# A change to a kernel

A Trainium2 kernel in Tile. Each change is traced through the code before it is run; then its result is given, and at the end why.

## The inputs

The reference program's inputs, by name, type and shape:

~~~text
x: float32 [16, 128, 1024]
ctx_4096: float32 [16, 128, 1024]
g_xattn: float32 [1]
g_ffn: float32 [1]
L0_xattn_Wq: float32 [1024, 1024]
L0_xattn_Wk: float32 [1024, 256]
L0_xattn_Wv: float32 [1024, 256]
L0_xattn_Wo: float32 [1024, 1024]
L0_ffn_W_gate: float32 [2752, 1024]
L0_ffn_W_up: float32 [2752, 1024]
L0_ffn_W_down: float32 [1024, 2752]
~~~

## The kernel

This version passes the check below.

~~~python
import math
from contextlib import ExitStack
import concourse.bass as bass
import concourse.tile as tile
from concourse import bass_isa, mybir
from concourse._compat import with_exitstack
from concourse.bass import ts
from concourse.masks import make_identity
F32 = mybir.dt.float32
F32R = mybir.dt.float32r
AF = mybir.ActivationFunctionType
ALU = mybir.AluOpType
PSUM = bass.MemoryType.PSUM
DRAM = bass.MemoryType.DRAM
P = 128
NTOK = 2048
D = 1024
KT = D // P
FF = 2752
NFT = 22
HALF = FF - 21 * P
KV = 8
G = 4
HD = 32
TB = 512
NBLK = NTOK // TB
BPB = TB // P
EPS = 1e-5
SCALE = 1.0 / math.sqrt(HD)
CHUNKS = (range(0, 6), range(6, 12), range(12, 18), range(18, 22))
@with_exitstack
def flamingo_kernel(ctx: ExitStack, tc: tile.TileContext, x, ctxt, gx, gf, wqkv, wo, wgu, wd, out):
    nc = tc.nc
    def pool(name, side=None, space=None):
        kw = {"name": name, "bufs": 1}
        if side:
            kw["side"] = side
        if space:
            kw["space"] = space
        return tc.tile_pool(**kw)
    cst = ctx.enter_context(pool("cst", "left"))
    dr = ctx.enter_context(pool("dr", None, DRAM))
    psA = ctx.enter_context(pool("psA", None, PSUM))
    ap = ctx.enter_context(pool("ap", "left"))
    ident = cst.tile([P, P], F32, name="ident")
    make_identity(nc, ident)
    mhalf = cst.tile([P, 1], F32, name="mhalf")
    nc.gpsimd.memset(mhalf, -0.5)
    ones = cst.tile([P, KV], F32, name="ones")
    nc.gpsimd.memset(ones, 1.0)
    zeros = cst.tile([P, KV], F32, name="zeros")
    nc.gpsimd.memset(zeros, 0.0)
    gate = cst.tile([P, 2], F32, name="gate")
    nc.sync.dma_start(gate[:, 0:1], gx.partition_broadcast(P))
    nc.sync.dma_start(gate[:, 1:2], gf.partition_broadcast(P))
    tg = cst.tile([P, 2], F32, name="tg")
    nc.scalar.activation(tg, gate, AF.Tanh)
    qhd, qld, khd, kld, vd, x1d, xhd, xld = ([None] * NBLK for _ in range(8))
    for t in range(NBLK):
        qhd[t] = dr.tile([D, TB], F32, name=f"qhd{t}")
        qld[t] = dr.tile([D, TB], F32, name=f"qld{t}")
        khd[t] = dr.tile([KV * HD, TB], F32, name=f"khd{t}")
        kld[t] = dr.tile([KV * HD, TB], F32, name=f"kld{t}")
        vd[t] = dr.tile([TB, KV * 66], F32, name=f"vd{t}")
        x1d[t] = dr.tile([TB, D], F32, name=f"x1d{t}")
        xhd[t] = dr.tile([P, KT, TB], F32, name=f"xhd{t}")
        xld[t] = dr.tile([P, KT, TB], F32, name=f"xld{t}")
    def f32(a):
        return a.bitcast(F32)
    def split(h, l, src):
        nc.scalar.copy(h, src)
        nc.vector.tensor_tensor(l, src, f32(h), ALU.subtract)
    def mm3(ps, lh, ll, rh, rl, first, last):
        nc.tensor.matmul(ps, lh, rh, start=first, stop=False)
        nc.tensor.matmul(ps, lh, rl, start=False, stop=False)
        nc.tensor.matmul(ps, ll, rh, start=False, stop=last)
    def layernorm(sp, xt, xn):
        st = sp.tile([P, 2, 6], F32, name="bst", tag="bst", bufs=2)
        for i in range(2):
            nc.vector.bn_stats(st[:, i, :], xt[:, ts(i, 512)])
        mv = sp.tile([P, 2], F32, name="mv", tag="mv", bufs=2)
        nc.vector.bn_aggr(mv, st)
        ve = sp.tile([P, 1], F32, name="ve", tag="ve", bufs=2)
        nc.vector.tensor_scalar(ve, mv[:, 1:2], EPS, None, ALU.add)
        rs = sp.tile([P, 1], F32, name="rs", tag="rs", bufs=2)
        nc.gpsimd.tensor_tensor(rs, ve, mhalf, ALU.pow)
        nc.vector.tensor_scalar(xn, xt, mv[:, 0:1], rs, ALU.subtract, ALU.mult)
    def weight(sp, src, pre="w", bufs=2):
        raw = sp.tile([P, D], F32, name=pre + "raw", tag=pre + "raw", bufs=bufs)
        wh = sp.tile([P, D], F32R, name=pre + "h", tag=pre + "h", bufs=bufs)
        wl = sp.tile([P, D], F32R, name=pre + "l", tag=pre + "l", bufs=bufs)
        (nc.scalar if pre == "w" else nc.sync).dma_start(raw, src)
        split(wh, wl, raw)
        return wh, wl
    def project(pp, t):
        ah = pp.tile([P, KT, TB], F32R, name="ah", tag="ah", bufs=2)
        al = pp.tile([P, KT, TB], F32R, name="al", tag="al", bufs=2)
        for k in range(KT):
            raw = pp.tile([P, TB], F32, name="craw", tag="craw", bufs=3)
            nc.sync.dma_start(raw, ctxt[ts(k, P), ts(t, TB)])
            split(ah[:, k, :], al[:, k, :], raw)
        for f in range(2):
            wh, wl = weight(pp, wqkv[8 + f])
            ps = psA.tile([P, TB], F32, name="mm", tag="mm", bufs=4)
            for k in range(KT):
                mm3(ps, wh[:, ts(k, P)], wl[:, ts(k, P)], ah[:, k, :], al[:, k, :], k == 0, k == KT - 1)
            eh = pp.tile([P, TB], F32R, name="eh", tag="eh", bufs=2)
            el = pp.tile([P, TB], F32R, name="el", tag="el", bufs=2)
            split(eh, el, ps)
            nc.sync.dma_start(khd[t][ts(f, P), :], f32(eh))
            nc.sync.dma_start(kld[t][ts(f, P), :], f32(el))
        wv = [weight(pp, wqkv[10 + i]) for i in range(2)]
        for b in range(BPB):
            ps = psA.tile([P, TB], F32, name="mm", tag="mm", bufs=4)
            for k in range(KT):
                wh, wl = wv[k // 4]
                s = ts(k % 4, 256)
                mm3(ps[:, :256], ah[:, k, ts(b, P)], al[:, k, ts(b, P)], wh[:, s], wl[:, s], k == 0, k == KT - 1)
            vt = pp.tile([P, KV, 66], F32R, name="vt", tag="vt", bufs=2)
            pv = ps[:, :256].rearrange("p (h d) -> p h d", d=HD)
            nc.scalar.copy(vt[:, :, 0:HD], pv)
            nc.vector.tensor_copy(vt[:, :, HD : HD + 1], ones.unsqueeze(2))
            nc.vector.tensor_copy(vt[:, :, 2 * HD + 1 :], zeros.unsqueeze(2))
            nc.vector.tensor_tensor(vt[:, :, HD + 1 : 2 * HD + 1], pv, f32(vt[:, :, 0:HD]), ALU.subtract)
            nc.sync.dma_start(vd[t][ts(b, P), :], f32(vt).rearrange("p h d -> p (h d)"))
        ah = pp.tile([P, KT, TB], F32R, name="ah", tag="ah", bufs=2)
        al = pp.tile([P, KT, TB], F32R, name="al", tag="al", bufs=2)
        for b in range(BPB):
            xt = pp.tile([P, D], F32, name="xt", tag="xt", bufs=2)
            nc.sync.dma_start(xt, x[ts(t * BPB + b, P), :])
            layernorm(pp, xt, xt)
            for q in range(2):
                pt = psA.tile([P, 4, P], F32, name="ao", tag="ao", bufs=2)
                for i in range(4):
                    nc.tensor.transpose(pt[:, i, :], xt[:, ts(4 * q + i, P)], ident)
                s = (slice(None), slice(4 * q, 4 * q + 4), ts(b, P))
                split(ah[s], al[s], pt)
        for f in range(8):
            wh, wl = weight(pp, wqkv[f])
            ps = psA.tile([P, TB], F32, name="mm", tag="mm", bufs=4)
            for k in range(KT):
                mm3(ps, wh[:, ts(k, P)], wl[:, ts(k, P)], ah[:, k, :], al[:, k, :], k == 0, k == KT - 1)
            eh = pp.tile([P, TB], F32R, name="eh", tag="eh", bufs=2)
            el = pp.tile([P, TB], F32R, name="el", tag="el", bufs=2)
            split(eh, el, ps)
            nc.sync.dma_start(qhd[t][ts(f, P), :], f32(eh))
            nc.sync.dma_start(qld[t][ts(f, P), :], f32(el))
    def attend(wp, t):
        for b2 in range(BPB // 2):
            oh = ap.tile([P, KV, 2, P], F32R, name="oh", tag="oh")
            ol = ap.tile([P, KV, 2, P], F32R, name="ol", tag="ol")
            for bi in range(2):
                b = 2 * b2 + bi
                bt = ts(b, P)
                ks = ap.tile([96, KV, P], F32R, name="ks", tag="ks")
                kv_view = [a[t].rearrange("(h d) t -> d h t", d=HD)[:, :, bt] for a in (khd, kld)]
                nc.sync.dma_start(f32(ks[0:32]), kv_view[0])
                nc.sync.dma_start(f32(ks[32:64]), kv_view[1])
                nc.sync.dma_start(f32(ks[64:96]), kv_view[0])
                vt = ap.tile([P, KV, 66], F32R, name="vta", tag="vta", bufs=2)
                nc.sync.dma_start(f32(vt).rearrange("p h d -> p (h d)"), vd[t][bt, :])
                sums = ap.tile([P, 32], F32, name="sums", tag="sums")
                oraw = ap.tile([P, KV, P], F32, name="big", tag="big", bufs=2)
                for c in range(KV // 2):
                    qs = ap.tile([96, 2 * G, P], F32R, name="qs", tag="qs", bufs=2)
                    qv = [a[t].rearrange("(h d) t -> d h t", d=HD)[:, ts(c, 2 * G), bt] for a in (qhd, qld)]
                    nc.sync.dma_start(f32(qs[0:32]), qv[0])
                    nc.sync.dma_start(f32(qs[32:64]), qv[0])
                    nc.sync.dma_start(f32(qs[64:96]), qv[1])
                    dt_ = ap.tile([P, 2, TB], F32, name="dt", tag="dt", bufs=2)
                    for j in range(2):
                        ps = psA.tile([P, TB], F32, name="sc", tag="sc", bufs=1)
                        nc.tensor.matmul(ps, ks[:, 2 * c + j, :], qs[:, ts(j, G), :], start=True, stop=True)
                        ss = dt_[:, j, :]
                        nc.scalar.copy(ss, ps)
                        mx = ap.tile([P, TB], F32, name="mx", tag="mx", bufs=2)
                        nc.gpsimd.partition_all_reduce(mx, ss, P, bass_isa.ReduceOp.max)
                        nc.vector.tensor_tensor(ss, ss, mx, ALU.subtract)
                    nc.scalar.activation(dt_, dt_, AF.Exp, scale=SCALE)
                    ph = ap.tile([P, 2, TB], F32R, name="ph", tag="ph")
                    pl = ap.tile([P, 2, TB], F32R, name="pl", tag="pl")
                    split(ph, pl, dt_)
                    os_ = ap.tile([33, 2, TB], F32, name="os", tag="os", bufs=2)
                    for j in range(2):
                        po = psA.tile([P, TB], F32, name="av", tag="av", bufs=1)
                        h = 2 * c + j
                        nc.tensor.matmul(po[:33], vt[:, h, 0:33], ph[:, j, :], start=True, stop=False)
                        nc.tensor.matmul(po[:33], vt[:, h, 0:33], pl[:, j, :], start=False, stop=False)
                        nc.tensor.matmul(po[:33], vt[:, h, 33:66], ph[:, j, :], start=False, stop=True)
                        nc.scalar.copy(os_[:, j, :], po[:33])
                    for g in range(G):
                        nc.sync.dma_start(oraw[ts(g, HD), ts(c, 2), :], os_[0:32, :, ts(g, P)])
                    nc.sync.dma_start(sums[ts(c, 32), :], os_[32:33, :, :])
                rc = ap.tile([P, 32], F32, name="rc", tag="rc")
                nc.vector.reciprocal(rc, sums)
                rd = dr.tile([KV, G, P], F32, name="rd", tag="rd", bufs=2)
                nc.sync.dma_start(rd.rearrange("h g (a b) -> (h g a) b", b=32), rc)
                rr = ap.tile([P, KV, P], F32, name="big", tag="big", bufs=2)
                for g in range(G):
                    nc.sync.dma_start(rr[ts(g, HD)], rd[:, g, :].partition_broadcast(HD))
                nc.vector.tensor_tensor(oraw, oraw, rr, ALU.mult)
                split(oh[:, :, bi, :], ol[:, :, bi, :], oraw)
            x1 = [ap.tile([P, D], F32, name="x1", tag="x1", bufs=2) for _ in range(2)]
            for bi in range(2):
                nc.sync.dma_start(x1[bi], x[ts(t * BPB + 2 * b2 + bi, P), :])
            for dh in range(2):
                acc = [psA.tile([P, TB], F32, name="ao", tag="ao", bufs=2) for _ in range(2)]
                for u in range(4):
                    wh, wl = weight(ap, wo[2 * u : 2 * u + 2, :, ts(dh, TB)].rearrange("u p d -> p u d"), "wo", 1)
                    for i in range(2):
                        kv = 2 * u + i
                        for bi in range(2):
                            mm3(acc[bi], oh[:, kv, bi, :], ol[:, kv, bi, :], wh[:, ts(i, TB)], wl[:, ts(i, TB)], kv == 0, kv == KV - 1)
                for bi in range(2):
                    s = x1[bi][:, ts(dh, TB)]
                    nc.vector.scalar_tensor_tensor(s, acc[bi], tg[:, 0:1], s, ALU.mult, ALU.add)
            for bi in range(2):
                b = 2 * b2 + bi
                nc.sync.dma_start(x1d[t][ts(b, P), :], x1[bi])
                xn = ap.tile([P, D], F32, name="big", tag="big", bufs=2)
                layernorm(ap, x1[bi], xn)
                for q in range(2):
                    pt = psA.tile([P, 4, P], F32, name="ao", tag="ao", bufs=2)
                    for i in range(4):
                        nc.tensor.transpose(pt[:, i, :], xn[:, ts(4 * q + i, P)], ident)
                    eh = ap.tile([P, 4, P], F32R, name="e2h", tag="e2h")
                    el = ap.tile([P, 4, P], F32R, name="e2l", tag="e2l")
                    split(eh, el, pt)
                    nc.sync.dma_start(xhd[t][:, ts(q, 4), ts(b, P)], f32(eh))
                    nc.sync.dma_start(xld[t][:, ts(q, 4), ts(b, P)], f32(el))
    def feed(fp, t):
        ah = fp.tile([P, KT, TB], F32R, name="fh", tag="fh")
        al = fp.tile([P, KT, TB], F32R, name="fl", tag="fl")
        for q in range(2):
            nc.sync.dma_start(f32(ah[:, ts(q, 4), :]), xhd[t][:, ts(q, 4), :])
            nc.sync.dma_start(f32(al[:, ts(q, 4), :]), xld[t][:, ts(q, 4), :])
        yr = fp.tile([P, BPB, D], F32, name="yr", tag="yr")
        nc.sync.dma_start(yr, x1d[t].rearrange("(b p) d -> p b d", p=P))
        def proj(unit):
            wh, wl = weight(fp, wgu[unit])
            ps = psA.tile([P, TB], F32, name="mm", tag="mm", bufs=4)
            for k in range(KT):
                mm3(ps, wh[:, ts(k, P)], wl[:, ts(k, P)], ah[:, k, :], al[:, k, :], k == 0, k == KT - 1)
            return ps
        for ci, chunk in enumerate(CHUNKS):
            hs = {}
            for f in chunk:
                n = P if f < 21 else HALF
                sg = fp.tile([P, TB], F32, name="sg", tag="sg", bufs=2)
                hh = fp.tile([P, TB], F32R, name="hh", tag="hh", bufs=7)
                hl = fp.tile([P, TB], F32R, name="hl", tag="hl", bufs=7)
                pg = proj(2 * f)
                nc.scalar.activation(sg[:n], pg[:n], AF.Silu)
                if f < 21:
                    pu = proj(2 * f + 1)
                    nc.vector.tensor_tensor(sg, pu, sg, ALU.mult)
                    split(hh, hl, sg)
                else:
                    up = fp.tile([P, TB], F32, name="up", tag="up")
                    nc.scalar.copy(up[:n], pg[n:])
                    nc.vector.tensor_tensor(sg[:n], up[:n], sg[:n], ALU.mult)
                    split(hh[:n], hl[:n], sg[:n])
                    nc.vector.tensor_copy(hh[n:], f32(hl[:n]))
                hs[f] = hh, hl
            fs = list(chunk)
            for dh in range(2):
                acc = [psA.tile([P, TB], F32, name="mm", tag="mm", bufs=4) for _ in range(BPB)]
                for u in range(0, len(fs), 2):
                    raw = fp.tile([P, D], F32, name="wraw", tag="wraw", bufs=2)
                    wh = fp.tile([P, D], F32R, name="wh", tag="wh", bufs=2)
                    wl = fp.tile([P, D], F32R, name="wl", tag="wl", bufs=2)
                    if fs[u + 1] < 21:
                        nc.scalar.dma_start(
                            raw.rearrange("p (u d) -> p u d", u=2),
                            wd[ts(fs[u] // 2, 2 * P), ts(dh, TB)].rearrange("(u p) d -> p u d", p=P),
                        )
                    else:
                        nc.scalar.dma_start(raw[:, :TB], wd[ts(fs[u], P), ts(dh, TB)])
                        for z in range(2):
                            nc.scalar.dma_start(raw[ts(z, HALF), TB:], wd[21 * P :, ts(dh, TB)])
                    split(wh, wl, raw)
                    for i in range(2):
                        f = fs[u + i]
                        hh, hl = hs[f]
                        first, last = u + i == 0, u + i == len(fs) - 1
                        s = ts(i, TB)
                        for b in range(BPB):
                            if f < 21:
                                mm3(acc[b], hh[:, ts(b, P)], hl[:, ts(b, P)], wh[:, s], wl[:, s], first, last)
                            else:
                                nc.tensor.matmul(acc[b], hh[:, ts(b, P)], wh[:, s], start=first, stop=False)
                                nc.tensor.matmul(acc[b], hh[:HALF, ts(b, P)], wl[:HALF, s], start=False, stop=last)
                for b in range(BPB):
                    s = yr[:, b, ts(dh, TB)]
                    nc.vector.scalar_tensor_tensor(s, acc[b], tg[:, 1:2], s, ALU.mult, ALU.add)
                    if ci == len(CHUNKS) - 1:
                        nc.sync.dma_start(out[ts(t * BPB + b, P), ts(dh, TB)], s)
    with pool("pp", "right") as pp:
        project(pp, 0)
        attend(pp, 0)
        for t in range(1, NBLK):
            project(pp, t)
    with pool("fp", "right") as fp:
        for t in range(NBLK):
            if t + 1 < NBLK:
                attend(fp, t + 1)
            feed(fp, t)
def kernel(**inputs):
    import numpy as np
    import concourse.bacc as bacc
    from concourse.bass_utils import run_bass_kernel_spmd as run
    c = np.ascontiguousarray
    w = {k[3:]: np.asarray(v) for k, v in inputs.items() if k.startswith("L0_")}
    def units(a):
        return c(a.reshape(KT, P, -1, P).transpose(2, 1, 0, 3).reshape(-1, P, D))
    g, u = w["ffn_W_gate"].T, w["ffn_W_up"].T
    n = 21 * P
    gu = np.empty((43, P, D), np.float32)
    gu[0:42:2] = units(c(g[:, :n]))
    gu[1:42:2] = units(c(u[:, :n]))
    gu[42:] = units(np.concatenate([g[:, n:], u[:, n:]], axis=1))
    wv = w["xattn_Wv"].reshape(2, 4, P, 256).transpose(0, 2, 1, 3).reshape(2, P, D)
    arrays = {
        "in_x": c(np.asarray(inputs["x"]).reshape(NTOK, D)),
        "in_ctxt": c(np.asarray(inputs["ctx_4096"]).reshape(NTOK, D).T),
        "in_gx": c(np.asarray(inputs["g_xattn"]).reshape(1)),
        "in_gf": c(np.asarray(inputs["g_ffn"]).reshape(1)),
        "in_wqkv": np.concatenate([units(w["xattn_Wq"]), units(w["xattn_Wk"]), wv]),
        "in_wo": c(w["xattn_Wo"].reshape(KV, P, D)),
        "in_wgu": gu,
        "in_wd": c(w["ffn_W_down"].T),
    }
    nc = bacc.Bacc("TRN2", target_bir_lowering=False, num_devices=1)
    args = [nc.dram_tensor(k, a.shape, mybir.dt.from_np(a.dtype), kind="ExternalInput").ap() for k, a in arrays.items()]
    args.append(nc.dram_tensor("out_x", (NTOK, D), F32, kind="ExternalOutput").ap())
    with tile.TileContext(nc) as tc:
        flamingo_kernel(tc, *args)
    r = run(nc, [arrays], core_ids=[0])
    return r.results[0]["out_x"].reshape(16, P, D)
~~~

## The check

Each version is built for the chip and then run in the instruction-level simulator with its race detector on. The run must end, and the outputs must be finite and agree with the reference within bounds. A version can fail by a data race, a semaphore race, a deadlock, NaN or inf, wrong values, a read of memory that it has not written, or a refusal by the build. The simulator fills memory that was never written with NaN and refuses most reads of bytes that still belong to an earlier tile. Tile gives a tile its slot at its first write; tiles of one tag take their slots in the order in which the code first writes them, while other ready work may be reordered; a deadlock over slots is found when the kernel is built.

## Change 1, to the kernel above

~~~diff
--- before.py
+++ after.py
@@ -23,9 +23,12 @@
 G = 4
 HD = 32
 TB = 512
+VW = 3 * HD
 NBLK = NTOK // TB
 BPB = TB // P
 EPS = 1e-5
+PACE = 1.0
+EB = 1
 SCALE = 1.0 / math.sqrt(HD)
 CHUNKS = (range(0, 6), range(6, 12), range(12, 18), range(18, 22))
 @with_exitstack
@@ -42,26 +45,24 @@
     dr = ctx.enter_context(pool("dr", None, DRAM))
     psA = ctx.enter_context(pool("psA", None, PSUM))
     ap = ctx.enter_context(pool("ap", "left"))
+    sh = ctx.enter_context(pool("sh", "right"))
     ident = cst.tile([P, P], F32, name="ident")
     make_identity(nc, ident)
     mhalf = cst.tile([P, 1], F32, name="mhalf")
     nc.gpsimd.memset(mhalf, -0.5)
-    ones = cst.tile([P, KV], F32, name="ones")
+    ones = cst.tile([P, 1], F32, name="ones")
     nc.gpsimd.memset(ones, 1.0)
-    zeros = cst.tile([P, KV], F32, name="zeros")
-    nc.gpsimd.memset(zeros, 0.0)
     gate = cst.tile([P, 2], F32, name="gate")
     nc.sync.dma_start(gate[:, 0:1], gx.partition_broadcast(P))
     nc.sync.dma_start(gate[:, 1:2], gf.partition_broadcast(P))
     tg = cst.tile([P, 2], F32, name="tg")
     nc.scalar.activation(tg, gate, AF.Tanh)
-    qhd, qld, khd, kld, vd, x1d, xhd, xld = ([None] * NBLK for _ in range(8))
+    qd, kd, vd, od, x1d, xhd, xld = ([None] * NBLK for _ in range(7))
     for t in range(NBLK):
-        qhd[t] = dr.tile([D, TB], F32, name=f"qhd{t}")
-        qld[t] = dr.tile([D, TB], F32, name=f"qld{t}")
-        khd[t] = dr.tile([KV * HD, TB], F32, name=f"khd{t}")
-        kld[t] = dr.tile([KV * HD, TB], F32, name=f"kld{t}")
-        vd[t] = dr.tile([TB, KV * 66], F32, name=f"vd{t}")
+        qd[t] = dr.tile([KV // 2, 2, HD, 2 * G, TB], F32, name=f"qd{t}")
+        kd[t] = dr.tile([2, HD, KV, TB], F32, name=f"kd{t}")
+        od[t] = dr.tile([BPB, KV // 2, 2, P, 2 * P], F32, name=f"od{t}")
+        vd[t] = dr.tile([TB, KV * VW], F32, name=f"vd{t}")
         x1d[t] = dr.tile([TB, D], F32, name=f"x1d{t}")
         xhd[t] = dr.tile([P, KT, TB], F32, name=f"xhd{t}")
         xld[t] = dr.tile([P, KT, TB], F32, name=f"xld{t}")
@@ -74,7 +75,7 @@
         nc.tensor.matmul(ps, lh, rh, start=first, stop=False)
         nc.tensor.matmul(ps, lh, rl, start=False, stop=False)
         nc.tensor.matmul(ps, ll, rh, start=False, stop=last)
-    def layernorm(sp, xt, xn):
+    def layernorm(sp, xt, xn, eng):
         st = sp.tile([P, 2, 6], F32, name="bst", tag="bst", bufs=2)
         for i in range(2):
             nc.vector.bn_stats(st[:, i, :], xt[:, ts(i, 512)])
@@ -84,161 +85,191 @@
         nc.vector.tensor_scalar(ve, mv[:, 1:2], EPS, None, ALU.add)
         rs = sp.tile([P, 1], F32, name="rs", tag="rs", bufs=2)
         nc.gpsimd.tensor_tensor(rs, ve, mhalf, ALU.pow)
-        nc.vector.tensor_scalar(xn, xt, mv[:, 0:1], rs, ALU.subtract, ALU.mult)
-    def weight(sp, src, pre="w", bufs=2):
-        raw = sp.tile([P, D], F32, name=pre + "raw", tag=pre + "raw", bufs=bufs)
-        wh = sp.tile([P, D], F32R, name=pre + "h", tag=pre + "h", bufs=bufs)
-        wl = sp.tile([P, D], F32R, name=pre + "l", tag=pre + "l", bufs=bufs)
-        (nc.scalar if pre == "w" else nc.sync).dma_start(raw, src)
+        eng.tensor_scalar(xn, xt, mv[:, 0:1], rs, ALU.subtract, ALU.mult)
+    def weight(sp, src, pre="w", n=D, bufs=2):
+        raw = sp.tile([P, n], F32, name=pre + "raw", tag=pre + "raw", bufs=2)
+        wh = sp.tile([P, n], F32R, name=pre + "h", tag=pre + "h", bufs=bufs)
+        wl = sp.tile([P, n], F32R, name=pre + "l", tag=pre + "l", bufs=bufs)
+        nc.scalar.dma_start(raw, src)
         split(wh, wl, raw)
         return wh, wl
-    def project(pp, t):
-        ah = pp.tile([P, KT, TB], F32R, name="ah", tag="ah", bufs=2)
-        al = pp.tile([P, KT, TB], F32R, name="al", tag="al", bufs=2)
+    def project(pp, ps_, t):
+        ch = sh.tile([P, KT, TB], F32R, name="ah", tag="ah")
+        cl = sh.tile([P, KT, TB], F32R, name="al", tag="al")
         for k in range(KT):
-            raw = pp.tile([P, TB], F32, name="craw", tag="craw", bufs=3)
-            nc.sync.dma_start(raw, ctxt[ts(k, P), ts(t, TB)])
-            split(ah[:, k, :], al[:, k, :], raw)
-        for f in range(2):
-            wh, wl = weight(pp, wqkv[8 + f])
-            ps = psA.tile([P, TB], F32, name="mm", tag="mm", bufs=4)
+            raw = pp.tile([P, TB], F32, name="craw", tag="craw", bufs=2)
+            (nc.gpsimd if t else nc.scalar).dma_start(raw, ctxt[ts(k, P), ts(t, TB)])
+            split(ch[:, k, :], cl[:, k, :], raw)
+        qh = pp.tile([P, KT, TB], F32R, name="qh", tag="qh")
+        ql = pp.tile([P, KT, TB], F32R, name="ql", tag="ql")
+        xs = {}
+        def normed(b):
+            xs[b] = pp.tile([P, D], F32, name="xt", tag="xt", bufs=2)
+            (nc.gpsimd if t else nc.scalar).dma_start(xs[b], x[ts(t * BPB + b, P), :])
+            layernorm(pp, xs[b], xs[b], nc.vector)
+        def transposed(b):
+            for q in range(2):
+                pt = ps_.tile([P, 4, P], F32, name="mm", tag="mm", bufs=3)
+                for i in range(4):
+                    nc.tensor.transpose(pt[:, i, :], xs[b][:, ts(4 * q + i, P)], ident)
+                s = (slice(None), slice(4 * q, 4 * q + 4), ts(b, P))
+                split(qh[s], ql[s], pt)
+        def heads(w, ah, al, dst):
+            wh, wl = w
+            ps = ps_.tile([P, TB], F32, name="mm", tag="mm", bufs=3)
             for k in range(KT):
                 mm3(ps, wh[:, ts(k, P)], wl[:, ts(k, P)], ah[:, k, :], al[:, k, :], k == 0, k == KT - 1)
-            eh = pp.tile([P, TB], F32R, name="eh", tag="eh", bufs=2)
-            el = pp.tile([P, TB], F32R, name="el", tag="el", bufs=2)
-            split(eh, el, ps)
-            nc.sync.dma_start(khd[t][ts(f, P), :], f32(eh))
-            nc.sync.dma_start(kld[t][ts(f, P), :], f32(el))
-        wv = [weight(pp, wqkv[10 + i]) for i in range(2)]
-        for b in range(BPB):
-            ps = psA.tile([P, TB], F32, name="mm", tag="mm", bufs=4)
+            e = pp.tile([P, 2, TB], F32R, name="e", tag="e", bufs=EB)
+            split(e[:, 0, :], e[:, 1, :], ps)
+            nc.scalar.dma_start(dst.rearrange("s d h t -> (d h) s t"), f32(e))
+        def values(b, wv):
+            ps = ps_.tile([P, TB], F32, name="mm", tag="mm", bufs=3)
             for k in range(KT):
                 wh, wl = wv[k // 4]
                 s = ts(k % 4, 256)
-                mm3(ps[:, :256], ah[:, k, ts(b, P)], al[:, k, ts(b, P)], wh[:, s], wl[:, s], k == 0, k == KT - 1)
-            vt = pp.tile([P, KV, 66], F32R, name="vt", tag="vt", bufs=2)
+                mm3(ps[:, :256], ch[:, k, ts(b, P)], cl[:, k, ts(b, P)], wh[:, s], wl[:, s], k == 0, k == KT - 1)
+            vt = pp.tile([P, KV, VW], F32R, name="vt", tag="vt")
             pv = ps[:, :256].rearrange("p (h d) -> p h d", d=HD)
-            nc.scalar.copy(vt[:, :, 0:HD], pv)
-            nc.vector.tensor_copy(vt[:, :, HD : HD + 1], ones.unsqueeze(2))
-            nc.vector.tensor_copy(vt[:, :, 2 * HD + 1 :], zeros.unsqueeze(2))
-            nc.vector.tensor_tensor(vt[:, :, HD + 1 : 2 * HD + 1], pv, f32(vt[:, :, 0:HD]), ALU.subtract)
-            nc.sync.dma_start(vd[t][ts(b, P), :], f32(vt).rearrange("p h d -> p (h d)"))
-        ah = pp.tile([P, KT, TB], F32R, name="ah", tag="ah", bufs=2)
-        al = pp.tile([P, KT, TB], F32R, name="al", tag="al", bufs=2)
-        for b in range(BPB):
-            xt = pp.tile([P, D], F32, name="xt", tag="xt", bufs=2)
-            nc.sync.dma_start(xt, x[ts(t * BPB + b, P), :])
-            layernorm(pp, xt, xt)
-            for q in range(2):
-                pt = psA.tile([P, 4, P], F32, name="ao", tag="ao", bufs=2)
-                for i in range(4):
-                    nc.tensor.transpose(pt[:, i, :], xt[:, ts(4 * q + i, P)], ident)
-                s = (slice(None), slice(4 * q, 4 * q + 4), ts(b, P))
-                split(ah[s], al[s], pt)
+            split(vt[:, :, 2 * HD :], vt[:, :, :HD], pv)
+            nc.gpsimd.tensor_copy(vt[:, :, HD : 2 * HD], ones.unsqueeze(2).to_broadcast([P, KV, HD]))
+            nc.scalar.dma_start(vd[t][ts(b, P), :], f32(vt).rearrange("p h d -> p (h d)"))
+        for f in range(2):
+            w = weight(sh, wqkv[8 + f])
+            if f == 0:
+                normed(0)
+                normed(1)
+            heads(w, ch, cl, kd[t][:, ts(f, HD // 2)])
+            transposed(f)
+            normed(2 + f)
+        wv = [weight(sh, wqkv[10 + i]) for i in range(2)]
+        values(0, wv)
+        values(1, wv)
+        transposed(2)
+        values(2, wv)
+        transposed(3)
+        values(3, wv)
         for f in range(8):
-            wh, wl = weight(pp, wqkv[f])
-            ps = psA.tile([P, TB], F32, name="mm", tag="mm", bufs=4)
-            for k in range(KT):
-                mm3(ps, wh[:, ts(k, P)], wl[:, ts(k, P)], ah[:, k, :], al[:, k, :], k == 0, k == KT - 1)
-            eh = pp.tile([P, TB], F32R, name="eh", tag="eh", bufs=2)
-            el = pp.tile([P, TB], F32R, name="el", tag="el", bufs=2)
-            split(eh, el, ps)
-            nc.sync.dma_start(qhd[t][ts(f, P), :], f32(eh))
-            nc.sync.dma_start(qld[t][ts(f, P), :], f32(el))
-    def attend(wp, t):
+            heads(weight(sh, wqkv[f]), qh, ql, qd[t][f // 2, :, ts(f % 2, HD // 2)])
+    def load_batch(t, b):
+        bt = ts(b, P)
+        ks = ap.tile([96, KV, P], F32R, name="ks", tag="ks")
+        nc.sync.dma_start(f32(ks[:HD]), kd[t][0, :, :, bt])
+        nc.sync.dma_start(f32(ks[HD:]), kd[t].rearrange("s d h t -> (s d) h t")[:, :, bt])
+        vt = ap.tile([P, KV, VW], F32R, name="vta", tag="vta")
+        nc.sync.dma_start(f32(vt).rearrange("p h d -> p (h d)"), vd[t][bt, :])
+        return ks, vt
+    def load_heads(t, b, c):
+        qs = ap.tile([96, 2 * G, P], F32R, name="qs", tag="qs", bufs=2)
+        src = qd[t][c, :, :, :, ts(b, P)]
+        nc.sync.dma_start(f32(qs[: 2 * HD]), src.rearrange("s d h t -> (s d) h t"))
+        nc.sync.dma_start(f32(qs[2 * HD :]), src[0])
+        return qs
+    def attend(t, extra=None):
+        todo = [(b, c) for b in range(BPB) for c in range(KV // 2)]
+        batches, heads = {}, {}
+        def prefetch(n):
+            if n < len(todo):
+                b, c = todo[n]
+                if c == 0:
+                    batches[b] = load_batch(t, b)
+                heads[n] = load_heads(t, b, c)
+        def scores(n):
+            prefetch(n + 1)
+            b, c = todo[n]
+            ks, _ = batches[b]
+            qs = heads.pop(n)
+            pt = ap.tile([P, 2, TB], F32, name="dt", tag="dt", bufs=3)
+            for j in range(2):
+                ps = psA.tile([P, TB], F32, name="sc", tag="sc")
+                nc.tensor.matmul(ps, ks[:, 2 * c + j, :], qs[:, ts(j, G), :], start=True, stop=True)
+                ss = pt[:, j, :]
+                nc.scalar.copy(ss, ps)
+                mx = ap.tile([P, TB], F32, name="mx", tag="mx", bufs=2)
+                nc.gpsimd.partition_all_reduce(mx, ss, P, bass_isa.ReduceOp.max)
+                nc.vector.tensor_tensor(ss, ss, mx, ALU.subtract)
+            nc.scalar.activation(pt, pt, AF.Exp, scale=SCALE)
+            return pt
+        prefetch(0)
+        yield
+        probs = {0: scores(0)}
         for b2 in range(BPB // 2):
             oh = ap.tile([P, KV, 2, P], F32R, name="oh", tag="oh")
             ol = ap.tile([P, KV, 2, P], F32R, name="ol", tag="ol")
             for bi in range(2):
                 b = 2 * b2 + bi
-                bt = ts(b, P)
-                ks = ap.tile([96, KV, P], F32R, name="ks", tag="ks")
-                kv_view = [a[t].rearrange("(h d) t -> d h t", d=HD)[:, :, bt] for a in (khd, kld)]
-                nc.sync.dma_start(f32(ks[0:32]), kv_view[0])
-                nc.sync.dma_start(f32(ks[32:64]), kv_view[1])
-                nc.sync.dma_start(f32(ks[64:96]), kv_view[0])
-                vt = ap.tile([P, KV, 66], F32R, name="vta", tag="vta", bufs=2)
-                nc.sync.dma_start(f32(vt).rearrange("p h d -> p (h d)"), vd[t][bt, :])
-                sums = ap.tile([P, 32], F32, name="sums", tag="sums")
-                oraw = ap.tile([P, KV, P], F32, name="big", tag="big", bufs=2)
                 for c in range(KV // 2):
-                    qs = ap.tile([96, 2 * G, P], F32R, name="qs", tag="qs", bufs=2)
-                    qv = [a[t].rearrange("(h d) t -> d h t", d=HD)[:, ts(c, 2 * G), bt] for a in (qhd, qld)]
-                    nc.sync.dma_start(f32(qs[0:32]), qv[0])
-                    nc.sync.dma_start(f32(qs[32:64]), qv[0])
-                    nc.sync.dma_start(f32(qs[64:96]), qv[1])
-                    dt_ = ap.tile([P, 2, TB], F32, name="dt", tag="dt", bufs=2)
+                    n = 4 * b + c
+                    if n + 1 < len(todo):
+                        probs[n + 1] = scores(n + 1)
+                    _, vt = batches[b]
+                    pt = probs.pop(n)
+                    os_ = ap.tile([2 * HD, G, 2, P], F32, name="os", tag="os", bufs=2)
                     for j in range(2):
-                        ps = psA.tile([P, TB], F32, name="sc", tag="sc", bufs=1)
-                        nc.tensor.matmul(ps, ks[:, 2 * c + j, :], qs[:, ts(j, G), :], start=True, stop=True)
-                        ss = dt_[:, j, :]
-                        nc.scalar.copy(ss, ps)
-                        mx = ap.tile([P, TB], F32, name="mx", tag="mx", bufs=2)
-                        nc.gpsimd.partition_all_reduce(mx, ss, P, bass_isa.ReduceOp.max)
-                        nc.vector.tensor_tensor(ss, ss, mx, ALU.subtract)
-                    nc.scalar.activation(dt_, dt_, AF.Exp, scale=SCALE)
-                    ph = ap.tile([P, 2, TB], F32R, name="ph", tag="ph")
-                    pl = ap.tile([P, 2, TB], F32R, name="pl", tag="pl")
-                    split(ph, pl, dt_)
-                    os_ = ap.tile([33, 2, TB], F32, name="os", tag="os", bufs=2)
-                    for j in range(2):
-                        po = psA.tile([P, TB], F32, name="av", tag="av", bufs=1)
+                        ph = ap.tile([P, TB], F32R, name="ph", tag="ph", bufs=2)
+                        pl = ap.tile([P, TB], F32R, name="pl", tag="pl", bufs=2)
+                        split(ph, pl, pt[:, j, :])
+                        po = (extra if extra and j else psA).tile([P, TB], F32, name="av", tag="av")
                         h = 2 * c + j
-                        nc.tensor.matmul(po[:33], vt[:, h, 0:33], ph[:, j, :], start=True, stop=False)
-                        nc.tensor.matmul(po[:33], vt[:, h, 0:33], pl[:, j, :], start=False, stop=False)
-                        nc.tensor.matmul(po[:33], vt[:, h, 33:66], ph[:, j, :], start=False, stop=True)
-                        nc.scalar.copy(os_[:, j, :], po[:33])
-                    for g in range(G):
-                        nc.sync.dma_start(oraw[ts(g, HD), ts(c, 2), :], os_[0:32, :, ts(g, P)])
-                    nc.sync.dma_start(sums[ts(c, 32), :], os_[32:33, :, :])
-                rc = ap.tile([P, 32], F32, name="rc", tag="rc")
-                nc.vector.reciprocal(rc, sums)
-                rd = dr.tile([KV, G, P], F32, name="rd", tag="rd", bufs=2)
-                nc.sync.dma_start(rd.rearrange("h g (a b) -> (h g a) b", b=32), rc)
-                rr = ap.tile([P, KV, P], F32, name="big", tag="big", bufs=2)
-                for g in range(G):
-                    nc.sync.dma_start(rr[ts(g, HD)], rd[:, g, :].partition_broadcast(HD))
-                nc.vector.tensor_tensor(oraw, oraw, rr, ALU.mult)
-                split(oh[:, :, bi, :], ol[:, :, bi, :], oraw)
+                        nc.tensor.matmul(po[:VW], vt[:, h, :], ph, start=True, stop=False)
+                        nc.tensor.matmul(po[:VW], vt[:, h, :], pl, start=False, stop=True)
+                        oj = os_[:, :, j, :]
+                        po = po.rearrange("p (g t) -> p g t", g=G)
+                        nc.scalar.copy(oj, po[: 2 * HD])
+                        nc.vector.tensor_tensor(oj[:HD], po[2 * HD : VW], oj[:HD], ALU.add)
+                    nc.sync.dma_start(
+                        od[t][b, c].rearrange("s (d g) x -> (s d) (g x)", g=G), os_.rearrange("d g j t -> d (g j t)")
+                    )
+                    if c % 2:
+                        half = ap.tile([P, 2, 2, 2 * P], F32, name="half", tag="half", bufs=2)
+                        src = od[t][b, c - 1 : c + 1].rearrange("c s p x -> p c s x")
+                        nc.sync.dma_start(half, src)
+                        o = half[:, :, 0, :]
+                        nc.gpsimd.tensor_tensor(o, o, half[:, :, 1, :], ALU.divide)
+                        o = o.rearrange("p c (j t) -> p c j t", j=2)
+                        to = (slice(None), slice(2 * c - 2, 2 * c + 2), bi, slice(None))
+                        dst = [a[to].rearrange("p (c j) t -> p c j t", j=2) for a in (oh, ol)]
+                        split(*dst, o)
+                    yield
             x1 = [ap.tile([P, D], F32, name="x1", tag="x1", bufs=2) for _ in range(2)]
             for bi in range(2):
-                nc.sync.dma_start(x1[bi], x[ts(t * BPB + 2 * b2 + bi, P), :])
+                nc.scalar.dma_start(x1[bi], x[ts(t * BPB + 2 * b2 + bi, P), :])
             for dh in range(2):
                 acc = [psA.tile([P, TB], F32, name="ao", tag="ao", bufs=2) for _ in range(2)]
-                for u in range(4):
-                    wh, wl = weight(ap, wo[2 * u : 2 * u + 2, :, ts(dh, TB)].rearrange("u p d -> p u d"), "wo", 1)
-                    for i in range(2):
-                        kv = 2 * u + i
-                        for bi in range(2):
-                            mm3(acc[bi], oh[:, kv, bi, :], ol[:, kv, bi, :], wh[:, ts(i, TB)], wl[:, ts(i, TB)], kv == 0, kv == KV - 1)
+                for kv in range(KV):
+                    wh, wl = weight(ap, wo[kv, :, ts(dh, TB)], "wo", TB, 3)
+                    for bi in range(2):
+                        mm3(acc[bi], oh[:, kv, bi, :], ol[:, kv, bi, :], wh, wl, kv == 0, kv == KV - 1)
+                    if kv % 2:
+                        yield
                 for bi in range(2):
                     s = x1[bi][:, ts(dh, TB)]
                     nc.vector.scalar_tensor_tensor(s, acc[bi], tg[:, 0:1], s, ALU.mult, ALU.add)
             for bi in range(2):
                 b = 2 * b2 + bi
                 nc.sync.dma_start(x1d[t][ts(b, P), :], x1[bi])
-                xn = ap.tile([P, D], F32, name="big", tag="big", bufs=2)
-                layernorm(ap, x1[bi], xn)
+                xn = x1[bi]
+                layernorm(ap, xn, xn, nc.vector)
                 for q in range(2):
                     pt = psA.tile([P, 4, P], F32, name="ao", tag="ao", bufs=2)
                     for i in range(4):
                         nc.tensor.transpose(pt[:, i, :], xn[:, ts(4 * q + i, P)], ident)
-                    eh = ap.tile([P, 4, P], F32R, name="e2h", tag="e2h")
-                    el = ap.tile([P, 4, P], F32R, name="e2l", tag="e2l")
+                    eh = ap.tile([P, 4, P], F32R, name="woh", tag="woh", bufs=3)
+                    el = ap.tile([P, 4, P], F32R, name="wol", tag="wol", bufs=3)
                     split(eh, el, pt)
                     nc.sync.dma_start(xhd[t][:, ts(q, 4), ts(b, P)], f32(eh))
                     nc.sync.dma_start(xld[t][:, ts(q, 4), ts(b, P)], f32(el))
-    def feed(fp, t):
-        ah = fp.tile([P, KT, TB], F32R, name="fh", tag="fh")
-        al = fp.tile([P, KT, TB], F32R, name="fl", tag="fl")
-        for q in range(2):
-            nc.sync.dma_start(f32(ah[:, ts(q, 4), :]), xhd[t][:, ts(q, 4), :])
-            nc.sync.dma_start(f32(al[:, ts(q, 4), :]), xld[t][:, ts(q, 4), :])
+                yield
+    def arrive(tiles, t, ks):
+        for dst, src in zip(tiles, (xhd, xld)):
+            nc.gpsimd.dma_start(f32(dst[:, ks, :]), src[t][:, ks, :])
+    def room():
+        return [sh.tile([P, KT, TB], F32R, name=n, tag=n) for n in ("ah", "al")]
+    def feed(fp, ps_, t, own, ahead):
+        ah, al = own
         yr = fp.tile([P, BPB, D], F32, name="yr", tag="yr")
-        nc.sync.dma_start(yr, x1d[t].rearrange("(b p) d -> p b d", p=P))
         def proj(unit):
-            wh, wl = weight(fp, wgu[unit])
-            ps = psA.tile([P, TB], F32, name="mm", tag="mm", bufs=4)
+            wh, wl = weight(sh, wgu[unit])
+            ps = ps_.tile([P, TB], F32, name="mm", tag="mm", bufs=4)
             for k in range(KT):
                 mm3(ps, wh[:, ts(k, P)], wl[:, ts(k, P)], ah[:, k, :], al[:, k, :], k == 0, k == KT - 1)
             return ps
@@ -252,6 +283,7 @@
                 pg = proj(2 * f)
                 nc.scalar.activation(sg[:n], pg[:n], AF.Silu)
                 if f < 21:
+                    yield
                     pu = proj(2 * f + 1)
                     nc.vector.tensor_tensor(sg, pu, sg, ALU.mult)
                     split(hh, hl, sg)
@@ -262,13 +294,17 @@
                     split(hh[:n], hl[:n], sg[:n])
                     nc.vector.tensor_copy(hh[n:], f32(hl[:n]))
                 hs[f] = hh, hl
+                yield
             fs = list(chunk)
+            if ci == len(CHUNKS) - 1 and t + 1 < NBLK:
+                yield True
+                ahead.extend(room())
             for dh in range(2):
-                acc = [psA.tile([P, TB], F32, name="mm", tag="mm", bufs=4) for _ in range(BPB)]
+                acc = [ps_.tile([P, TB], F32, name="mm", tag="mm", bufs=4) for _ in range(BPB)]
                 for u in range(0, len(fs), 2):
-                    raw = fp.tile([P, D], F32, name="wraw", tag="wraw", bufs=2)
-                    wh = fp.tile([P, D], F32R, name="wh", tag="wh", bufs=2)
-                    wl = fp.tile([P, D], F32R, name="wl", tag="wl", bufs=2)
+                    raw = sh.tile([P, D], F32, name="wraw", tag="wraw", bufs=2)
+                    wh = sh.tile([P, D], F32R, name="wh", tag="wh", bufs=2)
+                    wl = sh.tile([P, D], F32R, name="wl", tag="wl", bufs=2)
                     if fs[u + 1] < 21:
                         nc.scalar.dma_start(
                             raw.rearrange("p (u d) -> p u d", u=2),
@@ -279,6 +315,12 @@
                         for z in range(2):
                             nc.scalar.dma_start(raw[ts(z, HALF), TB:], wd[21 * P :, ts(dh, TB)])
                     split(wh, wl, raw)
+                    if ci == 0 and u == 2:
+                        nc.gpsimd.dma_start(
+                            yr[:, :, ts(dh, TB)], x1d[t][:, ts(dh, TB)].rearrange("(b p) d -> p b d", p=P)
+                        )
+                    if ahead:
+                        arrive(ahead, t + 1, ts(2 * dh + u // 2, 2))
                     for i in range(2):
                         f = fs[u + i]
                         hh, hl = hs[f]
@@ -290,21 +332,41 @@
                             else:
                                 nc.tensor.matmul(acc[b], hh[:, ts(b, P)], wh[:, s], start=first, stop=False)
                                 nc.tensor.matmul(acc[b], hh[:HALF, ts(b, P)], wl[:HALF, s], start=False, stop=last)
+                    yield
                 for b in range(BPB):
                     s = yr[:, b, ts(dh, TB)]
                     nc.vector.scalar_tensor_tensor(s, acc[b], tg[:, 1:2], s, ALU.mult, ALU.add)
                     if ci == len(CHUNKS) - 1:
-                        nc.sync.dma_start(out[ts(t * BPB + b, P), ts(dh, TB)], s)
-    with pool("pp", "right") as pp:
-        project(pp, 0)
-        attend(pp, 0)
+                        nc.gpsimd.dma_start(out[ts(t * BPB + b, P), ts(dh, TB)], s)
+    with pool("pp", "right") as pp, pool("ps0", None, PSUM) as ps0:
+        project(pp, ps0, 0)
+        for _ in attend(0, ps0):
+            pass
         for t in range(1, NBLK):
-            project(pp, t)
-    with pool("fp", "right") as fp:
+            project(pp, ps0, t)
+    with pool("fp", "right") as fp, pool("ps1", None, PSUM) as ps1:
+        own = room()
+        for k in range(KT // 2):
+            arrive(own, 0, ts(k, 2))
+        follow = attend(1)
+        next(follow)
         for t in range(NBLK):
-            if t + 1 < NBLK:
-                attend(fp, t + 1)
-            feed(fp, t)
+            ahead = []
+            due = 0.0
+            for done in feed(fp, ps1, t, own, ahead):
+                if done:
+                    for _ in follow:
+                        pass
+                    follow = attend(t + 2) if t + 2 < NBLK else iter(())
+                    next(follow, None)
+                    continue
+                if ahead:
+                    continue
+                due += PACE
+                while due >= 1:
+                    next(follow, None)
+                    due -= 1
+            own = ahead
 def kernel(**inputs):
     import numpy as np
     import concourse.bacc as bacc
@@ -313,6 +375,8 @@
     w = {k[3:]: np.asarray(v) for k, v in inputs.items() if k.startswith("L0_")}
     def units(a):
         return c(a.reshape(KT, P, -1, P).transpose(2, 1, 0, 3).reshape(-1, P, D))
+    def heads(a):
+        return c(a.reshape(D, -1, 8, HD).transpose(0, 1, 3, 2).reshape(D, -1))
     g, u = w["ffn_W_gate"].T, w["ffn_W_up"].T
     n = 21 * P
     gu = np.empty((43, P, D), np.float32)
@@ -325,15 +389,15 @@
         "in_ctxt": c(np.asarray(inputs["ctx_4096"]).reshape(NTOK, D).T),
         "in_gx": c(np.asarray(inputs["g_xattn"]).reshape(1)),
         "in_gf": c(np.asarray(inputs["g_ffn"]).reshape(1)),
-        "in_wqkv": np.concatenate([units(w["xattn_Wq"]), units(w["xattn_Wk"]), wv]),
-        "in_wo": c(w["xattn_Wo"].reshape(KV, P, D)),
+        "in_wqkv": np.concatenate([units(heads(w["xattn_Wq"])), units(heads(w["xattn_Wk"])), wv]),
+        "in_wo": c(w["xattn_Wo"].reshape(KV, G, HD, D).transpose(0, 2, 1, 3).reshape(KV, P, D)),
         "in_wgu": gu,
         "in_wd": c(w["ffn_W_down"].T),
     }
     nc = bacc.Bacc("TRN2", target_bir_lowering=False, num_devices=1)
     args = [nc.dram_tensor(k, a.shape, mybir.dt.from_np(a.dtype), kind="ExternalInput").ap() for k, a in arrays.items()]
     args.append(nc.dram_tensor("out_x", (NTOK, D), F32, kind="ExternalOutput").ap())
-    with tile.TileContext(nc) as tc:
+    with tile.TileContext(nc, schedule_with_timeline_sim=True) as tc:
         flamingo_kernel(tc, *args)
     r = run(nc, [arrays], core_ids=[0])
     return r.results[0]["out_x"].reshape(16, P, D)
~~~

### Trace

1. The hunks in order, without judgement.
   - Constants: `VW = 96`, `PACE`, `EB = 1`.
   - Pools: new `sh` on the right, entered before `pp`/`fp`. `ones` becomes [P,1] and `zeros` goes.
   - DRAM: `qd`, `kd` and `od` replace four tensors, and `vd` rows become 8*96.
   - `layernorm` takes an engine. `weight` takes a width, and its raw tile always has 2 bufs.
   - `project`: tags `ah`/`al` (sh), `qh`/`ql`, `xt`, `e`, `vt`, and `mm` with 3 bufs in `ps0`.
   - `attend` becomes a generator with prefetch; tags `ks` and `vta` have 1 buf, `qs` 2, `dt` 3, `os` and `half` 2, `woh`/`wol` 3.
   - `feed` becomes a generator, with `room`/`arrive` and `mm` with 4 bufs in `ps1`.
   - Driver interleaving, host permutations of Wq, Wk and Wo, and a scheduling flag.

2. SBUF bytes per partition. `cst`: 512+4*32 = 640.
   - `ap`: ks 4096, vta 3072, qs 8192, dt 12288, mx 4096, oh+ol 16384, os 8192, ph+pl 8192, half 8192, x1 8192, woraw 4096, woh+wol 12288, small ones 320; sum 97600.
   - `sh`: ah+al 32768, weights 24576; sum 57344.
   - `pp`: craw 4096, qh+ql 32768, xt 8192, e 4096, vt 3072, small 320; sum 52544.
   - `fp`: yr 16384, sg 4096, hh+hl 28672, up 2048; sum 51200.
   - The first phase needs 640+97600+57344+52544 = 208128 and the second 206784. The limit by the Trainium skill's SBUF page is about 208 KiB, which leaves about 4,700 bytes. It fits.

3. PSUM banks. `psA` has sc 1, av 1, ao 2 = 4. `ps0` has mm 3 and av 1 (`extra`, for j=1 in block 0 only) = 4. `ps1` has mm 4. Each phase totals exactly 8. `attend(1)` onward passes no `extra`, so the closed `ps0` is never touched.

4. K and Q layout. `heads(a)` on the host orders columns as d*8+h within each group of 8 heads. Unit f of K gives partition p with d = 16f + p//8 and h = p%8. The write `"s d h t -> (d h) s t"` into `kd[t][:, ts(f, 16)]` has h stride 512 and d stride 4096 = 8*512, so (d h) merges. For Q, f=5 goes to group 2, d 16..31, which matches `qd[t][f // 2, :, ts(f % 2, 16)]`. Both halves of d are written before attention reads them.

5. Do the three 32-row bands pair correctly? `ks[:HD]` is K hi and `ks[HD:]` is (s d) = hi, lo. `qs[:64]` is hi, lo and `qs[64:]` is `src[0]`, hi. The products are hi·hi, Khi·Qlo and Klo·Qhi: the same three terms as before. s stride 32*8*512 equals 32 times the d stride in `kd` and likewise in `qd`, so (s d) merges.

6. V. `split(vt[:, :, 64:], vt[:, :, :32], pv)` puts hi at 64..95 and lo at 0..31; the GpSimd copy fills 32..63 with ones from [P,1,1] broadcast to [P,8,32]. All 96 columns are written before the DMA. The source is SBUF, so GpSimd touches no PSUM.

7. The output. `po[:96]` receives lo, sum and hi, each against ph and pl, with start on the first matmul and stop on the second. Rows 0..63 are copied to `oj`, then `po[64:96] + oj[:32]` goes to `oj[:32]`. Is that operand pair legal? The Vector page's quadrant refusal compares SBUF inputs with each other. Here there is one SBUF input and one PSUM input, which also satisfies the at-most-one-PSUM-input rule. The ScalarE copy and VectorE read of one bank are ordered by the write and read of `oj`. Legal.

8. `od`. `"s (d g) x -> (s d) (g x)"`: d stride 1024, s stride 32768 = 32*1024, g stride 256. The source is `(g j t)` = 1024 elements by 64 partitions. Row d*4+g therefore holds column j*128+t, s=0 the numerator and s=1 the sum replicated for every d. `half` takes both s for c-1 and c at odd c, both already written: c-1 in the preceding iteration, c just above. They share a DRAM tile, so the dependency is tracked. The sum is at least near 1 because the maximum is subtracted, so the divide yields neither inf nor NaN.

9. Slice `to` at c=1 is kv 0..3, at c=3 is 4..7, so all eight are filled for both `bi` before the Wo matmuls. Operands [P,2,2,128] have three free dimensions, within the 3-D patterns of tensor_tensor. Host Wo is transposed to rows d*4+g, matching the partitions of `oh`.

10. Suspicion: does `ks` with one slot deadlock? At n=3, `scores(3)` first calls `prefetch(4)`, which writes the next `ks`, while the matmuls on the old `ks` come later in code. The old tile's release needs those matmuls. They need old `ks` and `qs(3)`, loaded by `prefetch(3)`, and neither depends on the new `ks`. Other ready work may go ahead of the blocked DMA. The new `qs(4)` needs the slot of `qs(2)`, already used. No cycle.

11. The same for `vta`: the new one waits on the av matmuls of n=3, which sit one iteration later, after `scores(4)`. `scores(4)` needs the new `ks` and `qs(4)`, not the new `vta`. Its `dt` has three slots, with dt(3), dt(4) and the dt(2) being released. av(3) needs old vta, ph, pl and a PSUM slot freed by n=2. No edge leads back to the new vta; at n=7 and n=11 the same holds, and at n=15 `prefetch(16)` does nothing.

12. Project slots. `xt` has 2: normed 0,1, transposed(0), normed(2), transposed(1), normed(3); each third write follows a release in code. `wv` holds both wh/wl slots through values(3), and no `weight` call comes between. `e` with one slot only serialises. `qh` of block t+1 waits on the heads of block t, all earlier.

13. Wo weights: each kv uses one of three woh slots. `eh`/`el` reuse the tag with 2048 bytes as well. `x1` is normalised in place after the `x1d` DMA reads it, a tracked write after read.

14. Feed hand-over. Feed 0's `yield True` comes in the last chunk, after proj(42), the last reader of own `ah`/`al`. The driver drains `attend(1)`, so `xhd[1]` and `x1d[1]` are complete in code order, starts `attend(2)` and resumes; `room()` then makes the new tiles. The last chunk has u=0,2 and dh=0,1, so `ts(2*dh+u//2, 2)` takes 0,1,2,3: all 8 k are written. `own = ahead` has two tiles. Feed 2 drains `attend(3)` and sets `iter(())`; feed 3 has no True yield.

15. `yr`: chunk 0 has u=0,2,4; at u=2 each dh half is loaded before its additions. `x1d[t]` was completed during feed t-1, or by `attend(0)`. The new slot waits on the previous `out` DMAs, earlier in code. `arrive` and `yr` use the GpSimd queue with fp32 to fp32 views, no cast.

16. Interleaving shares no tags between `attend` (ap, psA) and `feed` (fp, sh, ps1). Each generator's two `ao` accumulators persist over yields, but no other code takes `ao`. The effect of `schedule_with_timeline_sim=True` lies in code not shown.

17. Weighing. No step found a fault. The riskiest new accesses are the one-slot `ks`/`vta` prefetches written ahead of the last reads of their predecessors; `ks, _ = batches[b]` with the already loaded `heads.pop(n)` closes them, since those readers need nothing from the new tiles. Left over are the narrow SBUF margin and GpSimd divide, for which the Trainium skill states no refusal. The forecast is a pass.

Verdict before the run: it passes the check (chance of passing: 82 in 100).

### Result

The version was refused by the build.

~~~text
AssertionError: tensor_tensor on nc.gpsimd: divide with in0 dt.float32, in1 dt.float32 and out dt.float32 has no Pool-engine datapath: with a floating-point out the Pool engine runs only pow, or add, subtract and mult on floating-point inputs (neuron-cc: NCC_IBIR766 "the Pool engine only supports pow/add/subtract/mult for float TensorTensor", or NCC_IXCG966 / NCC_IXCG083 when in0 is a 32- or 64-bit integer); use nc.vector.tensor_tensor
  line 401, in kernel: flamingo_kernel(tc, *args)
  line 343, in flamingo_kernel: for _ in attend(0, ps0):
  line 227, in attend: nc.gpsimd.tensor_tensor(o, o, half[:, :, 1, :], ALU.divide)
~~~

## Trying a fix

The message refuses a `tensor_tensor` on `nc.gpsimd` with `ALU.divide`, whose in0, in1 and out are all float32: with a floating-point out the Pool engine runs only pow, add, subtract and mult. Its line 227 is the `divide` in `attend`, reached from `attend(0, ps0)` at line 343. Change 1 set it off by replacing `nc.vector.reciprocal` and a vector multiply with that GpSimd division. Step 17 left the divide open as a risk without finding the fault. The repair has to keep numerator over sum in place in `o` on an engine that can divide. Both inputs are slices of `half` in SBUF, so only the engine has to change, as the message itself advises. The other GpSimd `tensor_tensor`, in `layernorm`, uses `ALU.pow`, which is allowed, so no other printed place has the slip.

~~~diff
--- before.py
+++ after.py
@@ -225,5 +225,5 @@
                         nc.sync.dma_start(half, src)
                         o = half[:, :, 0, :]
-                        nc.gpsimd.tensor_tensor(o, o, half[:, :, 1, :], ALU.divide)
+                        nc.vector.tensor_tensor(o, o, half[:, :, 1, :], ALU.divide)
                         o = o.rearrange("p c (j t) -> p c j t", j=2)
                         to = (slice(None), slice(2 * c - 2, 2 * c + 2), bi, slice(None))
~~~

The vector engine takes the division, with both inputs in SBUF and starting at partition 0, so the Pool refusal cannot recur there. Tiles, bytes, slots and the data flow into `split` stay as they were, and the SBUF total stays 208128. The new risk is small; the larger one is a fault that the early refusal hid, in later rearranged views, in the one-slot tags `ks` and `vta`, or in the second phase. A pass remains likely. Chance of passing: 82 in 100.

The patched version was refused by the build.

~~~text
DOES NOT COMPILE: (TensorTensor: I-842)Source Kernel "kernel:"File "kernel.py",line 227 [INTERNAL_ERROR] [NCC_IXCG966] Instruction engine check failed (DVE)
 6# 0x000055B54835B59B in bin/walrus_driver
[cut]
~~~

### A second try, on top of the first

The run shows that the first cause was right but its patch fell short: the Pool refusal is gone, and the same line 227 is now refused for the vector engine. The message names a `TensorTensor`, I-842, and says `Instruction engine check failed (DVE)` with NCC_IXCG966; the rest of its stack is cut. Line 227 is the patched `nc.vector.tensor_tensor` with `ALU.divide`, so a divide of two tensors is likely accepted on neither engine, though the message does not name the operation. The repair has to form numerator over sum without a tensor divide. The passing kernel did so with `nc.vector.reciprocal` and `ALU.mult`. The sum's slice of `half` has no later reader, so it can hold its own reciprocal. The multiply can return to GpSimd, where the first message lists float mult as allowed. No other printed line divides.

~~~diff
--- before.py
+++ after.py
@@ -225,5 +225,7 @@
                         nc.sync.dma_start(half, src)
                         o = half[:, :, 0, :]
-                        nc.vector.tensor_tensor(o, o, half[:, :, 1, :], ALU.divide)
+                        r = half[:, :, 1, :]
+                        nc.vector.reciprocal(r, r)
+                        nc.gpsimd.tensor_tensor(o, o, r, ALU.mult)
                         o = o.rearrange("p c (j t) -> p c j t", j=2)
                         to = (slice(None), slice(2 * c - 2, 2 * c + 2), bi, slice(None))
~~~

The reciprocal is an instruction the passing kernel used, and mult on float32 is in the first message's list for Pool, so both refusals should end. `r` lies inside `half`, so no byte is added to 208128, and the read after write between the engines is tracked. The sum is at least near 1, so the result stays finite. The remaining risk is a fault that code generation or the simulator had not reached. Chance of passing: 85 in 100.

The patched version passed the check.

The patched version passes, so the build takes `nc.vector.reciprocal(r, r)` and the GpSimd `ALU.mult`, and the run's values hold within bounds; it was not run on a chip. The patch cures the fault for the check. It gives up the single divide for a reciprocal and a multiply, which round separately. Moving the multiply to `nc.vector` would be another place to mend, untested here.

## Why change 1 failed

The deciding rule is the builder's own, printed in the first message: a Pool TensorTensor with a floating-point output has a short list of operations, and divide is outside it. The refusal comes at the call, before any scheduling, so memory and slots play no part. The earlier kernel was protected by `nc.vector.reciprocal(rc, sums)` followed by `nc.vector.tensor_tensor(oraw, oraw, rr, ALU.mult)`.

A second rule lay behind the advice to change the engine: the compiler back end also refuses the vector form, in its engine check. That message names a TensorTensor, the engine (DVE) and the line, but not the operation. VectorE `tensor_tensor` with `ALU.mult`, `ALU.add` and `ALU.subtract` stands elsewhere in the version that passes, so the divide is what it most likely refuses. The patched version forms the quotient as a reciprocal and a multiply instead, and the build takes that form.

On a chip. The build refuses this version, so no program exists and nothing reaches a chip.

The trace in hindsight. Step 8 went wrong. It covered the new divide only for its values ("so the divide yields neither inf nor NaN") and never asked whether an engine has a float divide of two tensors. Step 17 then named the GpSimd divide as left over and still forecast a pass, taking the lack of a refusal it knew of for permission. Step 6 had checked the engine's memory for the GpSimd copy, but no step checked the operation.

The printed code gave a warning: `ALU.divide` appears nowhere in the passing kernel, and its sole GpSimd `tensor_tensor` uses `ALU.pow`. The first try followed the message's advice on the engine and repeated the slip, since no vector `tensor_tensor` in that kernel divides either. The value argument of step 8 holds: the patched version passed with the sum's reciprocal.

To carry over. When a change puts a new ALU operation on `tensor_tensor`, check operation, dtypes and engine together. By the message, the Pool engine with a floating-point output runs only pow, or add, subtract and mult on floating-point inputs. A message that advises another engine does not establish that this engine takes the operation; a form that a passing version already uses is better evidence.
